# Rebalancing of the probability copies between the scalar and vector engines, and reordering of the last tile's projection, expert and output work

A Trainium2 kernel in raw Bass, reviewed for correctness before it was run.

## The reference

~~~python
import numpy as np
import jax
import jax.numpy as jnp
def _softmax(x, axis=-1):
    return jax.nn.softmax(x, axis=axis)
def _gelu(x):
    return jax.nn.gelu(x, approximate=True)
def _silu(x):
    return jax.nn.silu(x)
def _sigmoid(x):
    return jax.nn.sigmoid(x)
def _layernorm(x, axis=-1, eps=1e-05):
    m = jnp.mean(x, axis=axis, keepdims=True)
    v = jnp.var(x, axis=axis, keepdims=True)
    return (x - m) / jnp.sqrt(v + eps)
def _scatter_add(tgt, idx, src, axis=0):
    return tgt.at[idx].add(src)
def _segment_sum(src, seg, n):
    return jax.ops.segment_sum(src, seg, n)
kernel_name = 'mk_adaln_d1_jaxref_r8_d32ec3'
def setup_inputs(seed: int=0):
    np.random.seed(seed)
    _w = jnp.asarray
    def _L0_attn_setup():
        import jax, jax.numpy as jnp
        import numpy as np
        DIM = 128
        NUM_HEADS = 16
        DIM_HEAD = 64
        INNER = NUM_HEADS * DIM_HEAD
        def rotate_half(t):
            x1, x2 = jnp.split(t, 2, axis=-1)
            return jnp.concatenate([-x2, x1], axis=-1)
        def rope_pos(n, d, dtype=jnp.float32):
            inv_freq = 1.0 / 10000.0 ** (jnp.arange(0, d, 2, dtype=jnp.float32) / d)
            freqs = jnp.arange(n, dtype=jnp.float32)[:, None] * inv_freq[None, :]
            return jnp.concatenate([freqs, freqs], axis=-1).astype(dtype)
        def apply_rope(pos, t):
            return t * jnp.cos(pos) + rotate_half(t) * jnp.sin(pos)
        key = jax.random.key(seed)
        k1, k2, k3, k4 = jax.random.split(key, 4)
        b, n = (2, 256)
        x = jax.random.normal(k1, (b, n, DIM), dtype=jnp.float32)
        s = DIM ** (-0.5)
        Wq = jax.random.normal(k2, (DIM, INNER), dtype=jnp.float32) * s
        Wkv = jax.random.normal(k3, (DIM, 2 * DIM_HEAD), dtype=jnp.float32) * s
        Wo = jax.random.normal(k4, (INNER, DIM), dtype=jnp.float32) * INNER ** (-0.5)
        return {'x': x, 'Wq': Wq, 'Wkv': Wkv, 'Wo': Wo}
    _L0_attn_in = _L0_attn_setup()
    def _L0_ffn_setup():
        import jax, jax.numpy as jnp
        import numpy as np
        TOP_K = 2
        N_EXPERTS = 8
        key = jax.random.key(seed)
        k1, k2, k3, k4 = jax.random.split(key, 4)
        B, C, L, O, E = (8, 512, 128, 128, N_EXPERTS)
        scale = 1.0 / np.sqrt(L)
        return {'x': jax.random.normal(k1, (B, C, L), dtype=jnp.float32), 'gate_w': jax.random.normal(k2, (E, L), dtype=jnp.float32) * scale, 'expert_w': jax.random.normal(k3, (E, O, L), dtype=jnp.float32) * scale, 'expert_b': jax.random.normal(k4, (E, O), dtype=jnp.float32) * scale}
    _L0_ffn_in = _L0_ffn_setup()
    _L0_c = _w((lambda *s: np.random.randn(*s).astype(np.float32) * 0.05)(2, 128))
    _L0_wmod = _w((lambda *s: np.random.randn(*s).astype(np.float32) * 0.05)(128, 6 * 128) * 128 ** (-0.5))
    _d = {'L0_attn_x': _L0_attn_in['x'], 'L0_attn_Wq': _L0_attn_in['Wq'], 'L0_attn_Wkv': _L0_attn_in['Wkv'], 'L0_attn_Wo': _L0_attn_in['Wo'], 'L0_ffn_gate_w': _L0_ffn_in['gate_w'], 'L0_ffn_expert_w': _L0_ffn_in['expert_w'], 'L0_ffn_expert_b': _L0_ffn_in['expert_b'], 'L0_c': _L0_c, 'L0_wmod': _L0_wmod}
    _x0 = _d['L0_attn_x']
    _d['L0_attn_x'] = jax.random.normal(jax.random.fold_in(jax.random.key(seed), 1), (2, 1024, 128), dtype=_x0.dtype)
    del _x0
    return _d
def reference(L0_attn_x, L0_attn_Wq, L0_attn_Wkv, L0_attn_Wo, L0_ffn_gate_w, L0_ffn_expert_w, L0_ffn_expert_b, L0_c, L0_wmod):
    def _L0_attn_ref(x, Wq, Wkv, Wo):
        import jax, jax.numpy as jnp
        import numpy as np
        DIM = 128
        NUM_HEADS = 16
        DIM_HEAD = 64
        INNER = NUM_HEADS * DIM_HEAD
        def rotate_half(t):
            x1, x2 = jnp.split(t, 2, axis=-1)
            return jnp.concatenate([-x2, x1], axis=-1)
        def rope_pos(n, d, dtype=jnp.float32):
            inv_freq = 1.0 / 10000.0 ** (jnp.arange(0, d, 2, dtype=jnp.float32) / d)
            freqs = jnp.arange(n, dtype=jnp.float32)[:, None] * inv_freq[None, :]
            return jnp.concatenate([freqs, freqs], axis=-1).astype(dtype)
        def apply_rope(pos, t):
            return t * jnp.cos(pos) + rotate_half(t) * jnp.sin(pos)
        b, n, _ = x.shape
        scale = DIM_HEAD ** (-0.5)
        q = x @ Wq
        kv = x @ Wkv
        k, v = jnp.split(kv, 2, axis=-1)
        q = q.reshape(b, n, NUM_HEADS, DIM_HEAD).transpose(0, 2, 1, 3)
        pos = rope_pos(n, DIM_HEAD, x.dtype)
        q = apply_rope(pos, q)
        k = apply_rope(pos, k)
        q = q * scale
        sim = jnp.einsum('bhid,bjd->bhij', q, k)
        causal = jnp.triu(jnp.ones((n, n), dtype=bool), k=1)
        neg = -jnp.finfo(sim.dtype).max
        sim = jnp.where(causal, neg, sim)
        sim = sim - jnp.max(sim, axis=-1, keepdims=True)
        attn = jax.nn.softmax(sim, axis=-1)
        out = jnp.einsum('bhij,bjd->bhid', attn, v)
        out = out.transpose(0, 2, 1, 3).reshape(b, n, INNER)
        return out @ Wo
    def _L0_ffn_ref(x, gate_w, expert_w, expert_b):
        import jax, jax.numpy as jnp
        import numpy as np
        TOP_K = 2
        N_EXPERTS = 8
        B, C, L = x.shape
        E, O, _ = expert_w.shape
        xt = x.reshape(-1, L)
        router_logits = jnp.einsum('tl,el->te', xt, gate_w)
        probs = jax.nn.softmax(router_logits.astype(jnp.float32), axis=-1)
        routing_weights, selected = jax.lax.top_k(probs, TOP_K)
        comb = jnp.sum(jax.nn.one_hot(selected, E, dtype=routing_weights.dtype) * routing_weights[..., None], axis=1)
        comb = comb.astype(x.dtype)
        out = jnp.zeros((xt.shape[0], O), dtype=x.dtype)
        for e in range(E):
            ye = xt @ expert_w[e].T + expert_b[e]
            out = out + ye * comb[:, e:e + 1]
        return out.reshape(B, C, O)
    x = L0_attn_x
    mod = (_silu(L0_c) @ L0_wmod).reshape(L0_c.shape[0], 6, 1, -1)
    sa, ca, ga, sb, cb, gb = (mod[:, 0], mod[:, 1], mod[:, 2], mod[:, 3], mod[:, 4], mod[:, 5])
    ga = (2 * (ga >= 0) - 1) * jnp.maximum(jnp.abs(ga), 0.25)
    gb = (2 * (gb >= 0) - 1) * jnp.maximum(jnp.abs(gb), 0.25)
    h = _layernorm(x, axis=-1) * (1 + ca) + sa
    x = x + ga * _L0_attn_ref(h, L0_attn_Wq, L0_attn_Wkv, L0_attn_Wo)
    h = _layernorm(x, axis=-1) * (1 + cb) + sb
    x = x + gb * _L0_ffn_ref(h, L0_ffn_gate_w, L0_ffn_expert_w, L0_ffn_expert_b)
    return x
_drawn_inputs = setup_inputs
def setup_inputs(seed=0):
    import zlib
    import numpy as np
    out = dict(_drawn_inputs(seed))
    spreads = {}
    factors = {'L0_ffn_expert_b': 6.066}
    for name, (base, spread) in spreads.items():
        noise = np.random.default_rng([zlib.crc32(name.encode()), seed]).standard_normal(out[name].shape)
        drawn = base * np.exp(spread * noise) if base else spread * noise
        out[name] = jnp.asarray(drawn.astype(out[name].dtype))
    for name, factor in factors.items():
        out[name] = (out[name] * factor).astype(out[name].dtype)
    return out
~~~

## The kernel before

This version passed the check below.

Parts that the change does not touch are left out, as marked.

~~~python
import numpy as np
import concourse.bass as bass
from concourse import mybir
from contextlib import ExitStack
B, N, DIM = 2, 1024, 128
HEADS, DH = 16, 64
HALF = DH // 2
EXPERTS, TOPK = 8, 2
T = 128
TILES = N // T
PAIRS = HEADS // 2
STEPS = PAIRS * B
TOTAL = TILES * STEPS
BANK = 512
SCALE = float(DH) ** -0.5
EPS = 1e-5
MASKED = 3.0e38
SA, CA, GA, SB, CB, GB = range(6)
LOOPS = ((2, 8), (10, 14))
def blocks(j):
    return j + 1
def uses(j):
    return 1 if blocks(j) <= 4 else 2
def stages(j, step):
    table = {
        0: [("kv", j + 1)],
        1: [("wo", j - 1), ("comb_T", j - 2)],
        9: [("norm2_T", j - 1), ("k_T", j + 1)],
        14: [("norm1_T", j + 2), ("router", j - 1)],
        15: [("bias", j - 2)],
    }
    if j == 0:
        table[0] = [("kv", 1), ("q_second", 0)]
    return [(name, t) for name, t in table.get(step, []) if 0 <= t < TILES]
HEAD = [("norm1_T", 0), ("kv", 0), ("q_first", 0), ("k_T", 0), ("norm1_T", 1)]
TAIL = [("comb_T", TILES - 2), ("bias", TILES - 2), ("norm2_T", TILES - 1), ("router", TILES - 1),
        ("comb_T", TILES - 1), ("bias", TILES - 1)]
FILLS = {"norm1_T": (0, 1), "kv": (0, 1), "q_first": (1, 1), "q_second": (1, 1), "k_T": (1, 0),
         "wo": (1, 0), "norm2_T": (0, 1), "router": (1, 0), "comb_T": (0, 1),
# ... lines 40 to 58 left out
AT_STEP, AT_STAGE = ledger()
RSTD = {(1, 0): 1, (1, 1): 2}
# ... lines 61 to 66 left out
def added(t, n):
    return n + (t * (STEPS + B) + B)
def summed_before(t, expert, b):
    return ((t - (TILES - 2)) * EXPERTS + expert) * B + b
def bank_counts(j, step):
    if isinstance(step, tuple):
        step, first = step
# ... lines 74 to 87 left out
def build(nc, x, wq, wkv, wo, gate, expert_w, expert_b, c_t, wmod,
          cos_q, sin_q, cos_k, sin_k, ident, mask, out):
    f32, f32r, bf16, u32 = mybir.dt.float32, mybir.dt.float32r, mybir.dt.bfloat16, mybir.dt.uint32
    ALU, ACT, AX = mybir.AluOpType, mybir.ActivationFunctionType, mybir.AxisListType
    ctx = ExitStack()
    with ctx:
        def sb(name, shape, dt=f32):
            return ctx.enter_context(nc.sbuf_tensor(name, shape, dt))
        def bank(name, shape):
            return ctx.enter_context(nc.psum_tensor(name, shape, f32))
        def sem(name):
            return ctx.enter_context(nc.semaphore(name))
# ... lines 100 to 148 left out
        P = [sb(f"P{i}", [T, N]) for i in range(2)]
        PT = [[sb(f"PT{i}{h}", [T, N]) for h in range(2)] for i in range(2)]
# ... lines 151 to 172 left out
        S = [bank(f"S{h}", [T, N]) for h in range(2)]
# ... lines 174 to 177 left out
        o_out, o_query, o_expert, o_recip = (o_ps[:, i * T:(i + 1) * T] for i in range(4))
        def last_bank(t, half, b):
            if t == TILES - 1:
                return S[b][:, half * BANK:(half + 1) * BANK]
# ... lines 182 to 209 left out
        q_turned = sem("q_turned")
        qT_ready = sem("qT_ready")
        scores = [sem("scores_even"), sem("scores_odd")]
        least_ready = [sem("least_even"), sem("least_odd")]
        probs = [sem("probs_even"), sem("probs_odd")]
        o_full = sem("o_full")
        o_free = sem("o_free")
        recips_ready = sem("recips_ready")
        rows_ready = sem("rows_ready")
        cols_ready = sem("cols_ready")
        wo_last = sem("wo_last")
        attn_last = sem("attn_last")
        x1_last = sem("x1_last")
        products = sem("products")
        summed = sem("summed")
        out_last = sem("out_last")
        x1_ready = sem("x1_ready")
        sorted_ready = sem("sorted_ready")
        router_exp = sem("router_exp")
        comb_ready = sem("comb_ready")
        y_added = sem("y_added")
        y_ready = sem("y_ready")
        out_ready = sem("out_ready")
        stored = sem("stored")
        dve_link, pool_link = sem("dve_link"), sem("pool_link")
        block = ctx.enter_context(nc.Block())
        @block.sync
        def _(sp):
            x_v = x.rearrange("b (j p) d -> p b j d", p=T)
            for b in range(B):
                sp.dma_start(x_sb[:, b, 0:2, :], x_v[:, b, 0:2, :]).then_inc(loaded["x0"], 16)
            sp.dma_start(ident_sb[:], ident).then_inc(loaded["consts"], 16)
            sp.dma_start(wkv_sb[:], wkv).then_inc(loaded["w"], 16)
# ... lines 243 to 250 left out
            for b in range(B):
                sp.dma_start(x_sb[:, b, 2:TILES, :], x_v[:, b, 2:TILES, :]).then_inc(loaded["x1"], 16)
            sp.dma_start(wo_sb[:], wo.rearrange("(h p) d -> p h d", p=2 * DH)).then_inc(loaded["late"], 16)
            sp.dma_start(we_sb[:], expert_w).then_inc(loaded["late"], 16)
# ... lines 255 to 262 left out
            def store(t):
                for b in range(B):
                    if t == TILES - 1:
                        sp.wait_ge(out_last, b + 1)
                    else:
                        sp.wait_ge(out_ready, B * t + b + 1)
                    sp.dma_start(out[b, t * T:(t + 1) * T, :], (y_last if t == TILES - 1 else out_sb)[b][:]).then_inc(stored, 16)
            for j in range(TILES):
                if j >= 1:
# ... lines 272 to 276 left out
                if j >= 1:
                    sp.wait_ge(q_ready, (j - 1) * STEPS + PAIRS)
                with sp.Fori(1, PAIRS // 2) as hp:
                    for b in range(B):
# ... lines 281 to 294 left out
        def _(pe):
# ... lines 296 to 311 left out
                at, pieces = score_chunks(j)
                for c0, c1 in pieces:
                    nc.tensor.matmul(S[h][:, at + c0:at + c1], qT[b][:, h, :], k_stack[:, 0, b, c0:c1],
                                     start=True, stop=False)
                    nc.tensor.matmul(S[h][:, at + c0:at + c1], qT[b][:, h, :], k_stack[:, 1, b, c0:c1],
                                     start=False, stop=(c1 < width))
                nc.tensor.matmul(S[h][:, at + width - T:at + width], ident_bf[:], mask_bf[:],
                                 start=False, stop=True).then_inc(scores[h], 1)
            def turn_probs(j, s, step, h):
                a, b = bank_counts(j, step)
                pe.wait_ge(probs[h], s + 1)
                nb = blocks(j)
                if uses(j) == 1:
                    chunks = [((bankA, bankB)[h], (fullA, fullB)[h], (freeA, freeB)[h], (a, b)[h], 0, nb)]
                else:
                    chunks = [(bankA, fullA, freeA, a + h, 0, 4), (bankB, fullB, freeB, b + h, 4, nb)]
                for bank_, full, free, count, k0, k1 in chunks:
                    fill(free, count)
                    for k in range(k0, k1):
                        last = nc.tensor.transpose(bank_[:, (k - k0) * T:(k - k0 + 1) * T],
                                                   P[h][:, k * T:(k + 1) * T], ident_sb[:])
                    last.then_inc(full, 1)
            def product_read(j, step):
                if isinstance(step, int) and step == 0:
                    if j >= 3:
                        pe.wait_ge(y_added, added(j - 3, STEPS))
                elif j >= 2:
                    pe.wait_ge(y_added, step + added(j - 2, 0))
            def side_work(j, s, step, hp, b, last_in_bank):
                if not (isinstance(s, int) and s < 1):
                    if isinstance(s, int) and s == 1:
# ... lines 343 to 346 left out
                if j + 1 < TILES:
                    ins = nc.tensor.matmul(o_query, h1T[:, (j + 1) % 2, b, :], wq_sb[:, bass.ds(hp * 2 * DH, 2 * DH)],
                                           start=True, stop=True)
                    if last_in_bank:
                        ins.then_inc(o_full, 1)
                if j >= 2:
                    nc.tensor.matmul(o_expert, h2T[:, j % 2, b, :], we_sb[:, bass.ds(hp * DIM, DIM)],
                                     start=True, stop=True)
            def pv(j, s, step, b):
                pe.wait_ge(rows_ready, s + 1)
                nc.tensor.transpose(o_recip, recip_rows[b][:].rearrange("p h d -> p (h d)"), ident_sb[:])
                a_count, b_count = bank_counts(j, step)
                pe.wait_ge(freeA, a_count + uses(j))
                pe.wait_ge(freeB, b_count + uses(j))
                nb = blocks(j)
                for k in range(nb):
                    for h in range(2):
                        last = nc.tensor.matmul(o_out[h * DH:(h + 1) * DH, :], v_sb[:, b, k, :],
                                                PT[b][h][:, k * T:(k + 1) * T],
                                                start=(k == 0), stop=(k == nb - 1))
                last.then_inc(o_full, 1)
            def stage(name, t):
                a, b = AT_STAGE[name, t]
                if name == "norm1_T":
                    pe.wait_ge(normed1_ready, t + 1)
                    fill(freeB, b)
                    for i in range(B):
                        last = nc.tensor.transpose(bankB[:, i * T:(i + 1) * T], normed1[:, i, :], ident_sb[:])
                    last.then_inc(fullB, 1)
                elif name == "kv":
                    pe.wait_ge(freeB, AT_STAGE["norm1_T", t][1] + 1)
                    fill(freeB, b)
                    for i in range(B):
                        last = nc.tensor.matmul(bankB[:, i * 2 * DH:(i + 1) * 2 * DH], h1T[:, t % 2, i, :], wkv_sb[:],
                                                start=True, stop=True)
                    last.then_inc(fullB, 1)
                elif name in ("q_first", "q_second"):
                    c = int(name == "q_second")
# ... lines 385 to 388 left out
                elif name == "k_T":
                    pe.wait_ge(k_ready, t + 1)
                    fill(freeA, a)
                    for k in range(2):
                        for i in range(B):
                            last = nc.tensor.transpose(
                                bankA[:, (2 * k + i) * T:(2 * k + i + 1) * T].bitcast(f32r),
                                k_split[:, i, k:k + 2, :].rearrange("p s d -> p (s d)"), ident_r[:])
                    last.then_inc(fullA, 1)
                elif name == "wo":
                    pe.wait_ge(o_free, (t + 1) * STEPS)
# ... lines 400 to 425 left out
                elif name == "bias":
                    pe.wait_ge(freeB, AT_STAGE["comb_T", t][1] + 1)
                    fill(freeA, a)
                    for i in range(B):
                        last = nc.tensor.matmul(bankA[:, i * DIM:(i + 1) * DIM], combT[:, i, :], eb_sb[:],
                                                start=True, stop=True)
                    last.then_inc(fullA, 1)
            def last_products(t, half, b):
                if t == TILES - 1 and half == 1:
                    pe.wait_ge(summed, summed_before(t - 1, 4 * b + 3, 0) + 1)
                nc.tensor.matmul(last_bank(t, half, b), h2T[:, t % 2, b, :], we_sb[:, half * BANK:(half + 1) * BANK],
                                 start=True, stop=True).then_inc(products, 1)
            def last_projection(b, first, end):
                pe.wait_ge(o_free, TOTAL - 2)
                for hp in range(first, end):
                    last = nc.tensor.matmul(S[b][:, 0:DIM], oT[(TILES - 1) % 2][:, b, hp, :], wo_sb[:, hp, :],
                                            start=(hp == 0), stop=(hp == PAIRS - 1))
                if end == PAIRS:
                    last.then_inc(wo_last, 1)
            def one_step(j, step, at, hp, b, prev, nxt):
                s = step + j * STEPS
                if not (isinstance(s, int) and s + 2 >= TOTAL):
# ... lines 448 to 458 left out
            for n, m in enumerate((SA, CA, SB, CB)):
                last = nc.tensor.matmul(bankA[:, n * B:(n + 1) * B], wmod_sb[:, m * DIM:(m + 1) * DIM],
                                        silu[:, 2, :], start=True, stop=True)
            last.then_inc(fullA, 1)
            pe.wait_ge(loaded["consts"], 16)
            pe.wait_ge(loaded["w"], 32)
# ... lines 465 to 475 left out
            ka, kb = AT_STAGE["k_T", 0]
            pe.wait_ge(freeA, ka + 1)
            pe.wait_ge(masks_ready, 1)
            qk(0, 0, 0, 0)
# ... lines 480 to 482 left out
            for j in range(TILES):
                for step in plan(j):
                    if isinstance(step, tuple):
                        with pe.Fori(step[0] // 2, step[1] // 2) as hp:
                            for b in range(B):
                                at = hp * 2 + b
                                one_step(j, at, (at, step[0]), hp, b, (j, (at - 1, step[0])), j)
                        continue
                    prev = (j, step - 1) if step else ((j - 1, STEPS - 1) if j else None)
                    nxt = j if step < STEPS - 1 else (j + 1 if j + 1 < TILES else None)
                    if step == STEPS - 1 and nxt is not None:
                        pe.wait_ge(freeA, AT_STAGE["k_T", nxt][0] + 1)
                    one_step(j, step, step, step // 2, step % 2, prev, nxt)
                    if step == 0 and j == 1:
                        pe.wait_ge(loaded["late"], 64)
                    for name, t in stages(j, step):
                        stage(name, t)
            last_projection(1, 0, PAIRS - 1)
            pe.wait_ge(o_free, TOTAL - 1)
            last_projection(0, PAIRS - 1, PAIRS)
            pe.wait_ge(y_added, added(TILES - 3, STEPS))
            pv(TILES - 1, TOTAL - 1, STEPS - 1, 1)
            stage(*TAIL[0])
            pe.wait_ge(o_free, TOTAL)
            last_projection(1, PAIRS - 1, PAIRS)
            stage(*TAIL[1])
            for b in range(B):
                last_products(TILES - 2, 0, b)
            last_products(TILES - 2, 1, 0)
            stage(*TAIL[2])
            last_products(TILES - 2, 1, 1)
            stage(*TAIL[3])
            pe.wait_ge(attn_last, B)
            for half in range(2):
                for b in range(B):
                    last_products(TILES - 1, half, b)
            stage(*TAIL[4])
            stage(*TAIL[5])
        @block.scalar
        def _(act):
            act.dma_start(c_sb[:], c_t).then_inc(loaded["mod"], 16)
            act.dma_start(wmod_sb[:], wmod).then_inc(loaded["mod"], 16)
            def turn_queries(s, b):
                act.wait_ge(q_turned, s + 1)
                nc.scalar.copy(qT[b][:].rearrange("p h t -> p (h t)"), q_ps[:, 0:2 * T]).then_inc(qT_ready, 1)
            def keep_probs(j, s, at, b, h):
                a, _ = bank_counts(j, at)
                if uses(j) == 1 and h == 1:
                    return
                cols = min(blocks(j), 4) * T
                act.wait_ge(fullA, a + (h + 1))
                if not (isinstance(s, int) and s < 2):
                    act.wait_ge(o_full, s)
                nc.scalar.copy(PT[b][h][:, 0:cols], bankA[:, 0:cols]).then_inc(freeA, 1)
            def exponential(j, s, b, h, turned):
                act.wait_ge(least_ready[h], s + 1)
                if turned is not None:
                    act.wait_ge(*turned)
                width, at = blocks(j) * T, score_chunks(j)[0]
                nc.scalar.activation(P[h][:, 0:width], S[h][:, at:at + width], ACT.Exp,
                                     bias=least[:, h:h + 1], scale=-1.0,
                                     accum_out=sums[b][:, h:h + 1]).then_inc(probs[h], 1)
            def one_step(j, step, at, b, nxt):
                s = step + j * STEPS
                if not (isinstance(s, int) and s + 2 >= TOTAL):
                    turn_queries(s + 2, b)
                a, bb = bank_counts(j, at)
                for h in range(2):
                    keep_probs(j, s, at, b, h)
                    if nxt is not None:
# ... lines 553 to 556 left out
                        if not (isinstance(s, int) and s < 1):
                            act.wait_ge(recips_ready, s)
                        exponential(nxt, s + 1, 1 - b, h, turned)
            def stage(name, t):
                a, b = AT_STAGE[name, t]
                if name == "norm1_T":
                    act.wait_ge(fullB, b + 1)
                    if t == 0:
                        act.wait_ge(freeA, 1)
                    for i in range(B):
                        last = nc.scalar.activation(h1T[:, t % 2, i, :], bankB[:, i * T:(i + 1) * T], ACT.Identity,
                                                    bias=mod_cols[:, 0, i:i + 1], scale=mod_cols[:, 1, i:i + 1])
                    last.then_inc(freeB, 1)
                elif name == "norm2_T":
                    act.wait_ge(fullB, b + 1)
                    for i in range(B):
                        last = nc.scalar.activation(h2T[:, t % 2, i, :], bankB[:, i * T:(i + 1) * T], ACT.Identity,
                                                    bias=mod_cols[:, 2, i:i + 1], scale=mod_cols[:, 3, i:i + 1])
                    last.then_inc(freeB, 1)
                elif name == "q_first":
                    wide_highs(0)
                elif name == "router":
                    act.wait_ge(sorted_ready, t + 1)
                    for i in range(B):
                        last = nc.scalar.activation(e_sorted[:, i, :], sorted_l[:, i, :], ACT.Exp,
                                                    bias=neg_top[:, i:i + 1], accum_out=e_sum[:, i:i + 1])
                    last.then_inc(router_exp, 1)
                elif name == "k_T":
                    act.wait_ge(fullA, a + 1)
                    nc.scalar.copy(k_stack[:, :, :, t * T:(t + 1) * T],
                                   bankA[:].rearrange("p (s b t) -> p s b t", s=2, b=B)).then_inc(freeA, 1)
            def wide_highs(c):
                for i in range(B):
                    act.wait_ge(wide_sum, 2 * c + i + 1)
                    nc.scalar.copy(q_split[:, 0, i, 4 * c:4 * c + 4, :, 0, :].rearrange("p n h d -> p (n h) d"),
                                   wide_cos[:, i]).then_inc(wide_high, 1)
            act.wait_ge(halves_ready, 1)
            nc.scalar.activation(warm[:], minus_half[:], ACT.Exp)
            act.wait_ge(loaded["mod"], 32)
            nc.scalar.activation(silu[:, 0, :], c_sb[:], ACT.Exp, scale=-1.0).then_inc(silu_exp, 1)
            act.wait_ge(loaded["consts"], 16)
            nc.scalar.copy(ident_bf[:], ident_sb[:])
            nc.scalar.copy(ident_r[:], ident_sb[:])
            for name, t in HEAD[:-1]:
                stage(name, t)
                if name == "kv":
                    act.wait_ge(loaded["mask"], 16)
                    nc.scalar.copy(mask_bf[:], mask_sb[:]).then_inc(masks_ready, 1)
            turn_queries(0, 0)
            turn_queries(1, 1)
# ... lines 607 to 623 left out
                stage(name, t)
        @block.vector
        def _(dve):
            links = [0]
            def link(ins):
                links[0] += 1
                ins.then_inc(dve_link, 1)
                dve.wait_ge(dve_link, links[0])
            def smallest(j, s, h):
                dve.wait_ge(scores[h], s + 1)
                width, at = blocks(j) * T, score_chunks(j)[0]
                nc.vector.tensor_reduce(least[:, h:h + 1], S[h][:, at:at + width], AX.X, ALU.min)\
                    .then_inc(least_ready[h], 1)
            def keep_probs(j, s, at, b, h):
                _, bc = bank_counts(j, at)
                if uses(j) == 1 and h == 0:
                    return
                first = 0 if uses(j) == 1 else 4
                cols = (blocks(j) - first) * T
                dve.wait_ge(fullB, bc + 1 if uses(j) == 1 else bc + (h + 1))
                if not (isinstance(s, int) and s < 2):
                    dve.wait_ge(o_full, s)
                nc.vector.tensor_copy(PT[b][h][:, first * T:first * T + cols], bankB[:, 0:cols]).then_inc(freeB, 1)
            def reciprocals(j, s, b):
                dve.wait_ge(probs[1], s + 1)
                if not (isinstance(s, int) and s < 2):
                    dve.wait_ge(rows_ready, s - 1)
                nc.vector.reciprocal(recips[b][:], sums[b][:]).then_inc(recips_ready, 1)
                if j == 0:
                    dve.wait_ge(recips_ready, s + 1)
                    nc.vector.tensor_copy(recip_rows[b][:], recips[b][:].unsqueeze(2).to_broadcast([T, 2, DH]))\
                        .then_inc(rows_ready, 1)
            def expert(j, step, hp, b):
                dve.wait_ge(y_added, step + (added(j - 2, 0) - 1))
                nc.vector.scalar_tensor_tensor(out=y[b][:], in0=o_expert, scalar=comb[j % 2][:, b, bass.ds(hp, 1)],
                                               in1=y[b][:], op0=ALU.mult, op1=ALU.add).then_inc(y_added, 1)
                dve.wait_ge(y_added, step + added(j - 2, 0))
            def later(j):
                return uses(j) == 2
            def one_step(j, step, at, hp, b, nxt, prev, prev_hp, before):
                s = step + j * STEPS
                for h in range(2):
# ... lines 666 to 672 left out
            def outputs(j, step, s, hp, b, prev, prev_hp):
                dve.wait_ge(o_full, s + 1)
                if prev is not None:
                    nc.vector.tensor_copy(recip_cols[:], o_recip).then_inc(cols_ready, 1)
# ... lines 677 to 681 left out
                if prev is not None:
                    dve.wait_ge(cols_ready, s)
                    nc.vector.tensor_tensor(oT[prev % 2][:, 1 - b].rearrange("p h t -> p (h t)")
                                            [:, bass.ds(prev_hp * T, T)],
                                            o_out, recip_cols[:], ALU.mult).then_inc(o_free, 1)
                if 2 <= j < TILES and not later(j) and not (isinstance(step, int) and step == 0):
                    expert(j, step, hp, b)
# ... lines 689 to 703 left out
            def norm1(t):
                if t < TILES:
                    dve.wait_ge(rstd_ready, RSTD[1, t])
                    if t >= 1:
                        dve.wait_ge(fullB, AT_STAGE["norm1_T", t - 1][1] + 1)
                    normalise(x_sb[:, :, t, :], normed1, mean_var, rstd, normed1_ready)
            def norm2_stats(t):
# ... lines 711 to 727 left out
            def stage(name, t):
# ... lines 729 to 767 left out
                elif name == "comb_T":
                    dve.wait_ge(fullB, b + 1)
                    nc.vector.tensor_copy(combT[:], bankB[0:EXPERTS, 0:B * T].rearrange("p (b t) -> p b t", b=B))\
                        .then_inc(freeB, 1)
                elif name == "bias":
                    dve.wait_ge(fullA, a + 1)
                    if t < TILES - 2:
                        dve.wait_ge(y_added, added(t, STEPS - (1 if later(t + 2) else 0)))
                        for i in range(B):
                            last = nc.vector.tensor_tensor(y[i][:], y[i][:], bankA[:, i * DIM:(i + 1) * DIM], ALU.add)
                    else:
                        for i in range(B):
                            last = nc.vector.tensor_copy(y[i][:], bankA[:, i * DIM:(i + 1) * DIM])
                    last.then_inc(freeA, 1)
                    dve.wait_ge(freeA, a + 1)
            def sum_products(t, first, end):
                for e in range(first, end):
                    for i in range(B):
# ... lines 786 to 799 left out
            def gate_y(t, i):
                if t >= 1:
                    dve.wait_ge(out_ready, B * (t - 1) + i + 1)
                nc.vector.tensor_tensor(y_gated[i][:], y[i][:], gates[:, 1, i, :], ALU.mult).then_inc(y_ready, 1)
            def top_weights(t):
                dve.wait_ge(router_exp, t + 1)
# ... lines 806 to 813 left out
            def combine_weights(t):
                if t >= 2:
                    dve.wait_ge(y_ready, B * (t - 1))
                    dve.wait_ge(fullB, AT_STAGE["comb_T", t - 2][1] + 1)
                nc.vector.tensor_tensor(comb[t % 2][:], comb_k[:, :, 0, :], comb_k[:, :, 1, :], ALU.add).then_inc(comb_ready, 1)
                dve.wait_ge(comb_ready, t + 1)
            dve.wait_ge(loaded["x0"], 16 * B)
# ... lines 821 to 826 left out
            norm1(0)
            dve.wait_ge(fullA, 1)
            cols = bankA[:, 0:4 * B].rearrange("p (m b) -> p m b", b=B)
            nc.vector.tensor_copy(mod_cols[:, 0:4:2, :], cols[:, 0:4:2, :])
            nc.vector.tensor_scalar_add(mod_cols[:, 1:4:2, :], cols[:, 1:4:2, :], 1.0).then_inc(freeA, 1)
            norm1_stats(1)
            dve.wait_ge(loaded["tables0"], 64)
            for name, t in HEAD:
                if (name, t) == ("norm1_T", 1):
                    dve.wait_ge(loaded["tables"], 64)
                    norm1(1)
                    dve.wait_ge(gates_full, 1)
                    nc.vector.tensor_copy(gate_tmp[:, 2, :], S[1][:, 0:BANK]).then_inc(gates_read, 1)
                stage(name, t)
            for h in range(2):
                smallest(0, 0, h)
            def gate_rows(part):
                g = gate_tmp[:, 2, :]
                if part == 0:
                    link(nc.vector.tensor_scalar(gate_tmp[:, 0, :], g, -1.0, None, ALU.mult))
                    link(nc.vector.tensor_tensor(gate_tmp[:, 1, :], g, gate_tmp[:, 0, :], ALU.max))
                elif part == 1:
                    link(nc.vector.tensor_scalar(gate_tmp[:, 1, :], gate_tmp[:, 1, :], 0.25, None, ALU.max))
                    link(nc.vector.tensor_scalar(gate_tmp[:, 0, :], g, 0.0, 2.0, ALU.is_ge, ALU.mult))
                else:
                    link(nc.vector.tensor_scalar(gate_tmp[:, 0, :], gate_tmp[:, 0, :], -1.0, None, ALU.add))
                    link(nc.vector.tensor_tensor(gates[:].rearrange("p g b d -> p (g b d)"), gate_tmp[:, 0, :],
                                                 gate_tmp[:, 1, :], ALU.mult))
            for j in range(TILES):
                for step in plan(j):
                    if isinstance(step, tuple):
                        with dve.Fori(step[0] // 2, step[1] // 2) as hp:
# ... lines 859 to 881 left out
                    if step == 0 and j >= 2:
                        combine_weights(j - 2)
                        for i in range(B):
                            nc.vector.memset(y[i][:], 0.0).then_inc(y_added, 1)
                        if not later(j):
                            expert(j, 0, 0, 0)
                    if step in (8, 14, 15) and j == 0:
                        gate_rows((8, 14, 15).index(step))
                    if step == 0 and j == 0:
                        dve.wait_ge(loaded["x1"], 16 * B)
                        dve.wait_ge(consts_ready, 1)
                    if step == 8 and j >= 1:
                        norm2(j - 1)
                    if step == 9:
                        norm1(j + 2)
                    if step:
                        for name, t in stages(j, step):
                            stage(name, t)
                    if step == 1:
                        norm1_stats(j + 2)
                    if step == 1 and j == 0:
                        for i in range(B):
                            wide_low(1, i)
                    if step == STEPS - 1 and 1 <= j < TILES - 1:
                        top_weights(j - 1)
            expert(TILES - 1, STEPS - 1, PAIRS - 1, 1)
            dve.wait_ge(y_added, added(TILES - 3, STEPS))
            for i in range(B):
                gate_y(TILES - 3, i)
            def last_attention(i):
                tile_ = x_sb[:, i, TILES - 1, :]
                dve.wait_ge(wo_last, i + 1)
                nc.vector.tensor_tensor(attn[:, i, :], S[i][:, 0:DIM], gates[:, 0, i, :], ALU.mult)\
                    .then_inc(attn_last, 1)
                dve.wait_ge(attn_last, i + 1)
                nc.vector.tensor_tensor(tile_, tile_, attn[:, i, :], ALU.add).then_inc(x1_last, 1)
                dve.wait_ge(x1_last, i + 1)
                link(nc.vector.bn_stats(stats2[:, i, :], tile_))
                ins = nc.vector.bn_aggr(mean_var2[:, i, :], stats2[:, i, :])
                if i == B - 1:
                    ins.then_inc(stats_ready, 1)
# ... lines 923 to 925 left out
            combine_weights(TILES - 2)
            outputs(TILES - 1, STEPS, TOTAL, None, 0, TILES - 1, PAIRS - 1)
            stage(*TAIL[0])
            last_attention(1)
            stage(*TAIL[1])
            norm2(TILES - 1)
            sum_products(TILES - 2, 0, 4)
            stage(*TAIL[3])
            sum_products(TILES - 2, 4, 6)
            top_weights(TILES - 1)
            combine_weights(TILES - 1)
            sum_products(TILES - 2, 6, EXPERTS)
            dve.wait_ge(summed, summed_before(TILES - 1, 0, 0))
            for i in range(B):
                gate_y(TILES - 2, i)
            stage(*TAIL[4])
            sum_products(TILES - 1, 0, EXPERTS)
            dve.wait_ge(summed, summed_before(TILES, 0, 0))
            dve.wait_ge(fullA, AT_STAGE["bias", TILES - 1][0] + 1)
            for i in range(B):
                last = nc.vector.tensor_tensor(y_last[i][:], y_last[i][:], bankA[:, i * DIM:(i + 1) * DIM], ALU.add)
                link(last)
                link(nc.vector.tensor_tensor(y_last[i][:], y_last[i][:], gates[:, 1, i, :], ALU.mult))
                nc.vector.tensor_tensor(y_last[i][:], y_last[i][:], x_sb[:, i, TILES - 1, :], ALU.add).then_inc(out_last, 1)
        @block.gpsimd
        def _(pool):
            links = [0]
            def link(ins):
                links[0] += 1
                ins.then_inc(pool_link, 1)
                pool.wait_ge(pool_link, links[0])
            def inverse_deviation(count, mean_var_, var_eps_, rstd_):
                pool.wait_ge(stats_ready, count)
                link(nc.gpsimd.tensor_scalar(var_eps_[:], mean_var_[:, :, 1], EPS, None, ALU.add))
                nc.gpsimd.tensor_tensor(rstd_[:], var_eps_[:], minus_half[:], ALU.pow).then_inc(rstd_ready, 1)
            def keys(t):
                pool.wait_ge(freeB, AT_STAGE["kv", t][1] + 1)
                if t >= 1:
                    pool.wait_ge(fullA, AT_STAGE["k_T", t - 1][0] + 1)
                link(nc.gpsimd.tensor_tensor(k_cos[:], k_cos[:], k_sin[:], ALU.add))
                nc.gpsimd.tensor_copy(k_split[:, :, 2, :], k_cos[:])
# ... lines 967 to 969 left out
            def wide_queries(c):
                for i in range(B):
                    a, b = AT_STAGE[("q_first", "q_second")[c], 0]
                    pool.wait_ge((freeA, freeB)[i], (a, b)[i] + 1)
                    nc.gpsimd.tensor_tensor(wide_cos[:, i], wide_cos[:, i], wide_sin[:, i], ALU.add).then_inc(wide_sum, 1)
            def query_pair(j, step, hp, b):
                n = step + (j * STEPS + 1)
                pool.wait_ge(rope_parts, n)
                nc.gpsimd.tensor_tensor(rope_cos[:, b], rope_cos[:, b], rope_sin[:, b], ALU.add).then_inc(rope_sum, 1)
                pair = q_split[:, (j + 1) % 2, b, bass.ds(hp, 1)]
                pool.wait_ge(rope_sum, n)
# ... lines 981 to 984 left out
            def rows(s, b):
                pool.wait_ge(recips_ready, s + 1)
                if not (isinstance(s, int) and s < 2):
                    pool.wait_ge(o_full, s)
                nc.gpsimd.tensor_tensor(recip_rows[b][:], recips[b][:].unsqueeze(2).to_broadcast([T, 2, DH]),
                                        ones[:], ALU.mult).then_inc(rows_ready, 1)
            def residual(t):
                pool.wait_ge(freeA, AT_STAGE["wo", t][0] + 1)
                nc.gpsimd.tensor_tensor(x_sb[:, :, t, :], x_sb[:, :, t, :], attn[:], ALU.add).then_inc(x1_ready, 1)
            def result(t, i):
                pool.wait_ge(y_ready, B * t + i + 1)
                if t >= 1:
                    pool.wait_ge(stored, 16 * B * t)
                nc.gpsimd.tensor_tensor(out_sb[i][:], y_gated[i][:], x_sb[:, i, t, :], ALU.add).then_inc(out_ready, 1)
            nc.gpsimd.memset(minus_half[:], -0.5).then_inc(halves_ready, 1)
            pool.wait_ge(halves_ready, 1)
# ... lines 1001 to 1048 left out
def kernel(L0_attn_x, L0_attn_Wq, L0_attn_Wkv, L0_attn_Wo, L0_ffn_gate_w, L0_ffn_expert_w, L0_ffn_expert_b,
# ... lines 1050 to 1065 left out
    aps = [nc.dram_tensor(f"{k}_dram", v.shape, mybir.dt.from_np(v.dtype), kind="ExternalInput").ap()
           for k, v in arrays.items()]
    out = nc.dram_tensor("out_dram", (B, N, DIM), mybir.dt.float32, kind="ExternalOutput").ap()
# ... lines 1069 to 1072 left out
~~~

## The change

The change evens out the load between engines. Rows of five and six key blocks are now split about equally between `bankA` and `bankB`. For the first two query tiles the scalar engine takes both probability copies, which frees the vector engine.
At the end of the kernel, the last projection, expert products and combine-weight transpose are interleaved so that the tensor and vector engines wait less on each other. The last expert product of the step loop moves ahead of the bias stage, and the closing add, multiply and add are pipelined over the two batches with a `finishing` semaphore.

~~~diff
--- before.py
+++ after.py
@@ -20,8 +20,11 @@
 def blocks(j):
     return j + 1
 def uses(j):
     return 1 if blocks(j) <= 4 else 2
+def first_part(j):
+    return blocks(j) if uses(j) == 1 else (blocks(j) + 1) // 2
+ACT_ALONE = 2
 def stages(j, step):
     table = {
         0: [("kv", j + 1)],
         1: [("wo", j - 1), ("comb_T", j - 2)],
@@ -221,8 +224,9 @@
         attn_last = sem("attn_last")
         x1_last = sem("x1_last")
         products = sem("products")
         summed = sem("summed")
+        finishing = sem("finishing")
         out_last = sem("out_last")
         x1_ready = sem("x1_ready")
         sorted_ready = sem("sorted_ready")
         router_exp = sem("router_exp")
@@ -323,9 +327,10 @@
                 nb = blocks(j)
                 if uses(j) == 1:
                     chunks = [((bankA, bankB)[h], (fullA, fullB)[h], (freeA, freeB)[h], (a, b)[h], 0, nb)]
                 else:
-                    chunks = [(bankA, fullA, freeA, a + h, 0, 4), (bankB, fullB, freeB, b + h, 4, nb)]
+                    chunks = [(bankA, fullA, freeA, a + h, 0, first_part(j)),
+                              (bankB, fullB, freeB, b + h, first_part(j), nb)]
                 for bank_, full, free, count, k0, k1 in chunks:
                     fill(free, count)
                     for k in range(k0, k1):
                         last = nc.tensor.transpose(bank_[:, (k - k0) * T:(k - k0 + 1) * T],
@@ -496,14 +501,15 @@
                     if step == 0 and j == 1:
                         pe.wait_ge(loaded["late"], 64)
                     for name, t in stages(j, step):
                         stage(name, t)
-            last_projection(1, 0, PAIRS - 1)
+            last_projection(1, 0, 3)
             pe.wait_ge(o_free, TOTAL - 1)
             last_projection(0, PAIRS - 1, PAIRS)
             pe.wait_ge(y_added, added(TILES - 3, STEPS))
             pv(TILES - 1, TOTAL - 1, STEPS - 1, 1)
             stage(*TAIL[0])
+            last_projection(1, 3, PAIRS - 1)
             pe.wait_ge(o_free, TOTAL)
             last_projection(1, PAIRS - 1, PAIRS)
             stage(*TAIL[1])
             for b in range(B):
@@ -512,12 +518,13 @@
             stage(*TAIL[2])
             last_products(TILES - 2, 1, 1)
             stage(*TAIL[3])
             pe.wait_ge(attn_last, B)
-            for half in range(2):
-                for b in range(B):
-                    last_products(TILES - 1, half, b)
+            for b in range(B):
+                last_products(TILES - 1, 0, b)
+            last_products(TILES - 1, 1, 0)
             stage(*TAIL[4])
+            last_products(TILES - 1, 1, 1)
             stage(*TAIL[5])
         @block.scalar
         def _(act):
             act.dma_start(c_sb[:], c_t).then_inc(loaded["mod"], 16)
@@ -525,12 +532,17 @@
             def turn_queries(s, b):
                 act.wait_ge(q_turned, s + 1)
                 nc.scalar.copy(qT[b][:].rearrange("p h t -> p (h t)"), q_ps[:, 0:2 * T]).then_inc(qT_ready, 1)
             def keep_probs(j, s, at, b, h):
-                a, _ = bank_counts(j, at)
+                a, bc = bank_counts(j, at)
                 if uses(j) == 1 and h == 1:
+                    if j < ACT_ALONE:
+                        act.wait_ge(fullB, bc + 1)
+                        if not (isinstance(s, int) and s < 2):
+                            act.wait_ge(o_full, s)
+                        nc.scalar.copy(PT[b][h][:, 0:blocks(j) * T], bankB[:, 0:blocks(j) * T]).then_inc(freeB, 1)
                     return
-                cols = min(blocks(j), 4) * T
+                cols = first_part(j) * T
                 act.wait_ge(fullA, a + (h + 1))
                 if not (isinstance(s, int) and s < 2):
                     act.wait_ge(o_full, s)
                 nc.scalar.copy(PT[b][h][:, 0:cols], bankA[:, 0:cols]).then_inc(freeA, 1)
@@ -635,11 +647,11 @@
                 nc.vector.tensor_reduce(least[:, h:h + 1], S[h][:, at:at + width], AX.X, ALU.min)\
                     .then_inc(least_ready[h], 1)
             def keep_probs(j, s, at, b, h):
                 _, bc = bank_counts(j, at)
-                if uses(j) == 1 and h == 0:
+                if (uses(j) == 1 and h == 0) or j < ACT_ALONE:
                     return
-                first = 0 if uses(j) == 1 else 4
+                first = 0 if uses(j) == 1 else first_part(j)
                 cols = (blocks(j) - first) * T
                 dve.wait_ge(fullB, bc + 1 if uses(j) == 1 else bc + (h + 1))
                 if not (isinstance(s, int) and s < 2):
                     dve.wait_ge(o_full, s)
@@ -839,8 +851,10 @@
                     nc.vector.tensor_copy(gate_tmp[:, 2, :], S[1][:, 0:BANK]).then_inc(gates_read, 1)
                 stage(name, t)
             for h in range(2):
                 smallest(0, 0, h)
+            def s_last(j, step):
+                return j * STEPS + step == TOTAL - 1
             def gate_rows(part):
                 g = gate_tmp[:, 2, :]
                 if part == 0:
                     link(nc.vector.tensor_scalar(gate_tmp[:, 0, :], g, -1.0, None, ALU.mult))
@@ -893,8 +907,10 @@
                     if step == 8 and j >= 1:
                         norm2(j - 1)
                     if step == 9:
                         norm1(j + 2)
+                    if s_last(j, step):
+                        expert(j, step, PAIRS - 1, 1)
                     if step:
                         for name, t in stages(j, step):
                             stage(name, t)
                     if step == 1:
@@ -903,9 +919,8 @@
                         for i in range(B):
                             wide_low(1, i)
                     if step == STEPS - 1 and 1 <= j < TILES - 1:
                         top_weights(j - 1)
-            expert(TILES - 1, STEPS - 1, PAIRS - 1, 1)
             dve.wait_ge(y_added, added(TILES - 3, STEPS))
             for i in range(B):
                 gate_y(TILES - 3, i)
             def last_attention(i):
@@ -937,17 +952,23 @@
             sum_products(TILES - 2, 6, EXPERTS)
             dve.wait_ge(summed, summed_before(TILES - 1, 0, 0))
             for i in range(B):
                 gate_y(TILES - 2, i)
+            sum_products(TILES - 1, 0, 4)
             stage(*TAIL[4])
-            sum_products(TILES - 1, 0, EXPERTS)
+            sum_products(TILES - 1, 4, EXPERTS)
             dve.wait_ge(summed, summed_before(TILES, 0, 0))
             dve.wait_ge(fullA, AT_STAGE["bias", TILES - 1][0] + 1)
             for i in range(B):
-                last = nc.vector.tensor_tensor(y_last[i][:], y_last[i][:], bankA[:, i * DIM:(i + 1) * DIM], ALU.add)
-                link(last)
-                link(nc.vector.tensor_tensor(y_last[i][:], y_last[i][:], gates[:, 1, i, :], ALU.mult))
-                nc.vector.tensor_tensor(y_last[i][:], y_last[i][:], x_sb[:, i, TILES - 1, :], ALU.add).then_inc(out_last, 1)
+                nc.vector.tensor_tensor(y_last[i][:], y_last[i][:], bankA[:, i * DIM:(i + 1) * DIM], ALU.add)\
+                    .then_inc(finishing, 1)
+            for i in range(B):
+                dve.wait_ge(finishing, i + 1)
+                nc.vector.tensor_tensor(y_last[i][:], y_last[i][:], gates[:, 1, i, :], ALU.mult).then_inc(finishing, 1)
+            for i in range(B):
+                dve.wait_ge(finishing, B + i + 1)
+                nc.vector.tensor_tensor(y_last[i][:], y_last[i][:], x_sb[:, i, TILES - 1, :], ALU.add)\
+                    .then_inc(out_last, 1)
         @block.gpsimd
         def _(pool):
             links = [0]
             def link(ins):
~~~

## The check

The check is the build for the chip, then a run in the instruction-level simulator with its race detector on. The run must end, and the outputs must be finite and agree with the reference within bounds. The ways it can end:

A. it passes
B. a data race: two accesses to the same memory (SBUF, PSUM or DRAM) that nothing orders, a PSUM bank conflict among them
C. a semaphore race: a wait that different increments can meet, or an increment or clear that is not ordered with a wait and can change what the wait sees
D. deadlock or hang: instructions wait on each other for ever, whether the build finds the cycle, the simulator stops, or the run times out
E. NaN or inf turns up in an output or on the way
F. wrong values: finite, but they differ from the reference by more than the check allows
G. a read of memory that was never written or still holds another tile's data, or an access out of bounds
H. the build refuses the kernel: no space, an operand or instruction that the hardware rules do not allow, or a check of the builder such as low-precision accumulation
I. the chip stops the program with an error

## The review, before the run

**Split of the probability blocks.** `first_part(j)` gives 3+2, 3+3, 4+3 and 4+4 blocks for j = 4..7.
- The tensor engine's `chunks`, the scalar copy (`cols = first_part(j) * T`) and the vector copy (`first = ... first_part(j)`) all use the same number.
- Every part is at most 4 × 128 fp32 columns, one bank. `PT` is fully covered, and fills per bank are unchanged. Safe.

**Scalar engine alone for j < 2.**
- `bankB` still gets one fill and one `freeB` increment per step. The vector engine returns early under the same test, `j < ACT_ALONE`.
- The next fill waits on `freeB`, so increments from different engines stay in sequence.
- At j = 2 the vector engine takes over `PT[b][1]`. The chain is scalar copy, `freeB`, `pv`, `o_full`, then the vector engine's `wait_ge(o_full, s)`. Ordered.
- The vector engine loses an `o_full` wait for j < 2. The j = 0 write of `recip_rows` is still covered, because the previous step's `outputs` waits for `o_full` at `s + 1`.
- The scalar copy for h = 1 waits on `fullB`, which does not depend on the exponential queued behind it. No cycle found.

**Last projection in three pieces.** The `S[1]` group keeps `start` at hp 0 and `stop` at hp 7. The work in between goes to `S[0]`, `o_ps` and `bankB`. The `o_free` waits are sufficient.

**Last products and `comb_T`.**
- The order on `products` is unchanged.
- `last_products(7, 1, 1)` waits for `summed` ≥ 15. The vector engine reaches that in `sum_products(6, 6, 8)`, before it needs `fullB` for `comb_T`. No cycle.

**Closing chain.** `finishing` gets 1, 2 from the adds and 3, 4 from the multiplies. The waits are 1, 2 and then 3, 4, on one in-order engine. Each dependent step waits for its producer.

**Last expert product moved ahead of the bias.** This place deserves the least trust. At j = 7, step 15 the vector engine now runs `expert(7, 15, 7, 1)` and then `stage("bias", 5)`. Both update `y[1]`.

The numbers follow from `added(t, n) = n + (t * (STEPS + B) + B)`:
- `added(5, 0)` = 92, and experts 0..14 bring `y_added` to 107.
- `expert` at step 15 waits for 15 + 91 = 106, issues the update of `y[1]`, and will raise the count to 108.
- Its closing wait, `dve.wait_ge(y_added, step + added(j - 2, 0))`, is for 107. Expert 14 already met that value, so it does not cover the instruction just issued.
- The bias stage waits for `added(t, STEPS - (1 if later(t + 2) else 0))`. With t = 5, `later(7)` is true, so this is `added(5, 15)` = 107, again already met.
- The bias stage then adds `bankA` into `y[0]` and into `y[1]`.

The 15 in that wait suits the old order, where step 15's expert followed the bias. It still suits j = 4..6. For j = 7 it should now be 16, a wait for 108.

Nothing else supplies the edge. The `fullA` wait comes from a tensor engine that has only waited for `y_added` ≥ 107 at step 15. The wait for 108, `added(TILES - 3, STEPS)`, comes after the loop on both engines. So the bias instruction reads and rewrites `y[1]` with no semaphore after the expert instruction that writes it.

Being on one engine does not order the pair. The Trainium skill's page on VectorE says its drain does not make a same-engine read after write safe. The kernel agrees: `expert` waits for its own update two steps back, and the new closing chain waits on `finishing` although another instruction lies between.

In-order simulated execution would probably still give right values, so the race detector should report first. The main doubt is whether the detector accepts the intervening `y[0]` add as enough.

Operand shapes and dtypes follow existing patterns, and one more semaphore fits.

A 0.11, B 0.79, C 0.03, D 0.03, E 0.005, F 0.02, G 0.005, H 0.005, I 0.005.

Forecast: B

## The result

The version failed with a data race.

~~~text
RaceCondition: Single-core race (core 0)
READ(y1) without proper synchronization with prior op WRITE(y1) which is DVE instruction #1425, but this READ is only synchronized with DVE instructions through #1423.
Prior Instruction I-10534 : DVE TensorScalarPtr wait:S[y_added]>=106 out=[dt.float32@y1_set:[[128, 128], [1, 128]]] in=[dt.float32@o_ps_set+256:[[512, 128], [1, 128]], dt.float32@comb1_set+15:[[16, 128], [1, 1]], dt.float32@y1_set:[[128, 128], [1, 128]]] op0=AluOpType.mult reverse0=False op1=AluOpType.add reverse1=False apply_transpose=False is_tensor_scalar_addr=False is_scalar_tensor_tensor=True is_tensor_tensor_scan=False negate_second_output=False  update:S[y_added]++1
Current Instruction I-10539 : DVE TensorTensor out=[dt.float32@y1_set:[[128, 128], [1, 128]]] in=[dt.float32@y1_set:[[128, 128], [1, 128]], dt.float32@bankA_set+128:[[512, 128], [1, 128]]] op=AluOpType.add  update:S[freeA]++1
~~~

## The repair

A later version passed the same check. Against the failing version:

~~~diff
--- before.py
+++ after.py
@@ -16,20 +16,20 @@
 EPS = 1e-5
 MASKED = 3.0e38
 SA, CA, GA, SB, CB, GB = range(6)
 LOOPS = ((2, 8), (10, 14))
 def blocks(j):
     return j + 1
 def uses(j):
     return 1 if blocks(j) <= 4 else 2
 def first_part(j):
-    return blocks(j) if uses(j) == 1 else (blocks(j) + 1) // 2
-ACT_ALONE = 2
+    return blocks(j) if uses(j) == 1 else min(blocks(j) - 2, 4)
+ACT_ALONE = 1
 def stages(j, step):
     table = {
         0: [("kv", j + 1)],
         1: [("wo", j - 1), ("comb_T", j - 2)],
         9: [("norm2_T", j - 1), ("k_T", j + 1)],
         14: [("norm1_T", j + 2), ("router", j - 1)],
         15: [("bias", j - 2)],
     }
     if j == 0:
@@ -663,19 +663,18 @@
                 nc.vector.reciprocal(recips[b][:], sums[b][:]).then_inc(recips_ready, 1)
                 if j == 0:
                     dve.wait_ge(recips_ready, s + 1)
                     nc.vector.tensor_copy(recip_rows[b][:], recips[b][:].unsqueeze(2).to_broadcast([T, 2, DH]))\
                         .then_inc(rows_ready, 1)
             def expert(j, step, hp, b):
                 dve.wait_ge(y_added, step + (added(j - 2, 0) - 1))
                 nc.vector.scalar_tensor_tensor(out=y[b][:], in0=o_expert, scalar=comb[j % 2][:, b, bass.ds(hp, 1)],
                                                in1=y[b][:], op0=ALU.mult, op1=ALU.add).then_inc(y_added, 1)
-                dve.wait_ge(y_added, step + added(j - 2, 0))
             def later(j):
                 return uses(j) == 2
             def one_step(j, step, at, hp, b, nxt, prev, prev_hp, before):
                 s = step + j * STEPS
                 for h in range(2):
                     if nxt is not None:
                         smallest(nxt, s + 1, h)
                     keep_probs(j, s, at, b, h)
                     if h == 0 and before is not None:
@@ -778,19 +777,19 @@
                     link(last)
                     link(nc.vector.tensor_copy(top_idx_f[:], top_idx[:]))
                 elif name == "comb_T":
                     dve.wait_ge(fullB, b + 1)
                     nc.vector.tensor_copy(combT[:], bankB[0:EXPERTS, 0:B * T].rearrange("p (b t) -> p b t", b=B))\
                         .then_inc(freeB, 1)
                 elif name == "bias":
                     dve.wait_ge(fullA, a + 1)
                     if t < TILES - 2:
-                        dve.wait_ge(y_added, added(t, STEPS - (1 if later(t + 2) else 0)))
+                        dve.wait_ge(y_added, added(t, STEPS - (1 if later(t + 2) and t + 2 < TILES - 1 else 0)))
                         for i in range(B):
                             last = nc.vector.tensor_tensor(y[i][:], y[i][:], bankA[:, i * DIM:(i + 1) * DIM], ALU.add)
                     else:
                         for i in range(B):
                             last = nc.vector.tensor_copy(y[i][:], bankA[:, i * DIM:(i + 1) * DIM])
                     last.then_inc(freeA, 1)
                     dve.wait_ge(freeA, a + 1)
             def sum_products(t, first, end):
                 for e in range(first, end):
~~~

## Which parts matter

Each of these was run through the same check:

- only the part of the repair at lines 25 to 26 (from `return blocks(j) if uses(j) == 1 else (blocks(j) + 1) // 2`) of the failing version: failed with a data race, as before
- only the part of the repair at lines 672 to 672 (from `dve.wait_ge(y_added, step + added(j - 2, 0))`) of the failing version: failed with a data race, as before
- only the part of the repair at lines 787 to 787 (from `dve.wait_ge(y_added, added(t, STEPS - (1 if later(t + 2) else 0)))`) of the failing version: passed the check

## Why

The fault is a wait that was not updated when the order of two updates of `y[1]` changed.

The diff puts `expert(j, step, PAIRS - 1, 1)` under `if s_last(j, step):`, ahead of the loop over `stages(j, step)`. It removes `expert(TILES - 1, STEPS - 1, PAIRS - 1, 1)` from after the step loops. So at j = 7, step 15, the vector engine issues the last expert update and then the bias stage for t = 5. Both read and write `y[1]`.

The counts follow from `added(t, n)`, which is n + (t * 18 + 2).
- For t = 5, `added(5, 0)` is 92.
- The sixteen experts, 0 to 15, carry `y_added` from 92 to 108. Expert 14 brings it to 107 and expert 15 to 108.
- Expert 15 opens with a wait for 15 + 91 = 106. The message shows that wait on the prior instruction: `wait:S[y_added]>=106`.
- The scalar operand `comb1_set+15` also fits. It is `comb[1]` with b = 1 and hp = 7, that is 1 * 8 + 7.
- Expert 15 closes with `dve.wait_ge(y_added, step + added(j - 2, 0))`, which is 107. Expert 14 already meets that.
- The bias stage waits for `added(t, STEPS - (1 if later(t + 2) else 0))`. `later(7)` is true, so this is `added(5, 15)`, 107 again.

No semaphore wait therefore depends on expert 15 before the bias stage runs. The current instruction reads `y1_set` and `bankA_set+128`, which is the bias add for i = 1. The wait for 108, `dve.wait_ge(y_added, added(TILES - 3, STEPS))`, comes only after the loops.

In the old order the 107 was correct. Expert 15 came after the bias, and the bias stage ended with `dve.wait_ge(freeA, a + 1)`, which ordered the two the other way. The subtraction of one still belongs to tiles j = 4 to 6, whose last expert is not brought forward by `s_last`.

The repair that matters is the wait in the bias stage, which gains `and t + 2 < TILES - 1`. For t = 5 the stage now waits for `added(5, 16)`, 108. All increments up to expert 15's own are needed to reach that value, so the wait orders the read after that write. This is a cure, because the missing completion wait now exists. It cannot block, because expert 15 precedes it on the same engine. Run alone, this part passed the check.

The other two parts have nothing to do with this race.
- Changing `first_part` and `ACT_ALONE` only moves the split of the probability copies. Alone, it failed as before.
- Removing the closing wait in `expert` takes away a wait for 107 that expert 14 had already met. Alone, it failed as before.

Since the bias wait alone passed, the rest of the change got through the same check with its original split: the copies, the split last projection, the reordered products and the `finishing` chain.

The evidence does not settle which instruction #1423 is, since parts of the vector program are left out. Nor does it say what values the failing version would have produced.

## On a chip

Harm on a chip is possible but not shown. The Trainium skill's VectorE page says the drain does not make a same-engine read after write safe, and a stale read here would lose part of the last expert's contribution to `y[1]`. The same page reports that one intervening vector instruction removed the staleness in the cases it measured, and the bias add on `y[0]` lies between these two, so the ordering would rest on timing and not on any wait.

## The review in hindsight

The review was right in both the letter and the place. The deciding step was to put numbers on each `y_added` wait around the moved call: 106 to enter `expert`, 107 at its closing wait, 107 in the bias stage, and 108 only after the loop. That showed the closing wait in `expert` does not cover the instruction it follows, although it looks as if it does.

It also said why 107 had been right before, and that the wait should be for 108 at j = 7. The bias-wait part run on its own bears out the second.

It left one doubt: "whether the detector accepts the intervening `y[0]` add as enough". The run answers it, because the detector reported the pair with that add between them. The code already pointed that way. The new closing chain waits on `finishing` although the other batch's instruction lies between each producer and consumer, and the review cited this. The remark that in-order simulation would still give right values was marked as probable and stays untested.

## What to carry to other kernels

When an instruction that increments a counting semaphore is moved across a stage that waits on that counter, recompute the stage's threshold for that trip. An offset such as "minus one" in a threshold can encode the old order.
Check whether a wait placed after an instruction needs that instruction's own increment, or is already met by an earlier one.
Do not count program order on the vector engine, or one instruction in between, as ordering: the detector here rejected both, and the Trainium skill's VectorE page says a same-engine read after write needs more than the pipeline drain.
